# A change to a kernel

A Trainium2 kernel in raw Bass. Each change is traced through the code before it is run; then its result is given, and at the end why.

## The inputs

From the reference program:

~~~python
kernel_name = 'mk_cond_resid_d4_seqx_r4_9d0153'
~~~

The reference program's inputs, by name, type and shape:

~~~text
x: float32 [32, 64, 1024]
itok_B_78_3631: int32 [32]
itok_B_0_15: int32 [32]
itok_B_1_14: int32 [32]
itok_B_2_6: int32 [32]
L0_cond_log_dt: float32 [64]
L0_cond_C: float32 [64, 64, 2]
L0_cond_log_A_real: float32 [64, 64]
L0_cond_A_imag: float32 [64, 64]
L0_cond_D: float32 [64]
L1_cond_weight: float32 [16, 1024, 1024]
L2_cond_weight: float32 [16, 1024, 1024]
L3_cond_W_gate: float32 [2752, 1024]
L3_cond_W_up: float32 [2752, 1024]
L3_cond_W_down: float32 [1024, 2752]
L3_cond_A_gate: float32 [1, 16, 16, 1024]
L3_cond_B_gate: float32 [1, 16, 2752, 16]
L3_cond_A_up: float32 [1, 16, 16, 1024]
L3_cond_B_up: float32 [1, 16, 2752, 16]
L3_cond_A_down: float32 [1, 16, 16, 2752]
L3_cond_B_down: float32 [1, 16, 1024, 16]
~~~

## The kernel

This version passes the check below. Parts that the changes do not touch are left out, as marked.

~~~python
import math
from contextlib import ExitStack
import concourse.bass as bass
from concourse import mybir
F32 = mybir.dt.float32
F32R = mybir.dt.float32r
I32 = mybir.dt.int32
ALU = mybir.AluOpType
ACT = mybir.ActivationFunctionType
P = 128
B, H, L = 32, 64, 1024
LT = L // P
ROWS = B * H
NS = 64
KB = 32
KPAD = P + L
# ... lines 17 to 23 stand in the diff
NPICK = 16
STEPS = (B + NPICK) // 2
SPARE = 3
ROOM = STEPS + 2
assert STEPS % 2 == 0 and ROOM <= B
FF = 2752
FT = -(-FF // P)
F0 = 12
F1 = FT - F0
TILE = 512
NTILE = ROWS // TILE
TB = TILE // H
R = 16
NPAN = 2 + 2 * F0 + 1 + LT + 2 * F1 + 1 + LT
RAW = 4
PANB = 12
AD0 = 2 + 2 * F0
GU1 = AD0 + 1 + LT
AD1 = GU1 + 2 * F1
# ... lines 43 to 48 stand in the diff
PI = float.fromhex("0x1.921fb4p+1")
TWO_PI = 2 * math.pi
TWO_PI_1 = 6.28125
TWO_PI_2 = round((TWO_PI - TWO_PI_1) * 2 ** 19) / 2 ** 19
# ... lines 53 to 56 left out
def build(nc, ins, out):
    with ExitStack() as ctx:
        sem = lambda name: ctx.enter_context(nc.semaphore(name))
        def sb(stack, name, shape, dt=F32):
            return stack.enter_context(nc.sbuf_tensor(name, shape, dt))
        kpad = nc.dram_tensor("kpad", [H, KPAD], F32).ap()
        lora_a = nc.dram_tensor("picked_a", [NTILE, 2, P, TB, LT * R], F32).ap()
        lora_ad = nc.dram_tensor("picked_ad", [NTILE, P, TB, FT * R], F32).ap()
        lora_b = nc.dram_tensor("picked_b", [NTILE, 2 * FT, P, P], F32).ap()
        lora_bd = nc.dram_tensor("picked_bd", [NTILE, LT, P, P], F32).ap()
# ... lines 67 to 81 stand in the diff
            lenf = sb(s, "lenf", [P, B])
            lpos = sb(s, "lpos", [P, LT])
            lmask = sb(s, "lmask", [P, LT, B])
            kk = sb(s, "kk", [P, 2 * KB])
            quarter = sb(s, "quarter", [P, 4])
            ex = sb(s, "ex", [P, 12, H])
            exi = sb(s, "exi", [P, 2, H], I32)
            dta = sb(s, "dta", [P, 2, H])
            ct = sb(s, "ct", [P, 2, H])
            ang = sb(s, "ang", [P, CH, 2 * KB])
            turn = sb(s, "turn", [P, CH, 2 * KB])
            mag = sb(s, "mag", [P, CH, 2 * KB])
            red = sb(s, "red", [P, CH, 2 * KB])
            red2 = sb(s, "red2", [P, CH, KB])
            sin1 = sb(s, "sin1", [P, CH, 2 * KB])
            sin2 = sb(s, "sin2", [P, CH, KB])
            ge = sb(s, "ge", [P, CH, 2 * KB])
            ksb = sb(s, "ksb", [KB, CH, KB])
            zrow = sb(s, "zrow", [H, P])
            masked = sb(s, "masked", [P, 2, 2, LT, B])
            picki = sb(s, "picki", [2, B], I32)
            tri = sb(s, "tri", [2, B, B])
            seqs = sb(s, "seqs", [2, B])
# ... lines 105 to 132 stand in the diff
        consts = sem("consts")
        zero_set = sem("zero_set")
        zero_out = sem("zero_out")
# ... lines 136 to 138 left out
        u_in = [sem(f"u_in{i}") for i in range(2)]
# ... lines 140 to 148 left out
        k_out = sem("k_out")
        conv_done = sem("conv_done")
        conv_free = sem("conv_free")
        x1_done = sem("x1_done")
        w_in = [sem(f"w_in{i}") for i in range(WC)]
        table_ready = sem("table_ready")
        ident_set = sem("ident_set")
        mask_set = sem("mask_set")
        w_hi = sem("w_hi")
        w_lo = sem("w_lo")
# ... lines 159 to 163 left out
        step_added = sem("step_added")
        lora_out = sem("lora_out")
        raw_in = [sem(f"raw_in{i}") for i in range(RAW)]
        hi_ready = sem("hi_ready")
        lo_ready = sem("lo_ready")
        panel_done = sem("panel_done")
        rows_done = sem("rows_done")
        xh_ready = sem("xh_ready")
        xl_ready = sem("xl_ready")
# ... lines 173 to 177 left out
        act_ready = sem("act_ready")
        d_added = sem("d_added")
        y_out = sem("y_out")
        block = ctx.enter_context(nc.Block())
        PAIRS = H // 2
# ... lines 183 to 185 left out
            return ps[:, i, :]
        @block.sync
        def _(sp):
# ... lines 189 to 227 stand in the diff
                count = sp.value_load(turns[layer:layer + 1, 0:1], min_val=B // 4, max_val=STEPS // 2)
                with sp.Fori(0, count) as it:
                    for half in range(2):
                        pick = sp.value_load(table[layer:layer + 1, 0, bass.ds(it * 2 + half, 1)],
                                             min_val=0, max_val=NPICK - 1)
                        for c in range(WC):
# ... lines 234 to 240 stand in the diff
            def room(count):
                sp.wait_ge(lo_ready, count + 1)
            def load_adapter(n, count, t, k):
                room(count)
                load(n, count, lora_a[bass.ds(t, 1), k].rearrange("t p b w -> (t p) (b w)"))
            def load_down_adapter(n, t, first, tiles):
                room(t * NPAN + n)
                sp.dma_start(raw[:, n % RAW, 0:TB * tiles * R].rearrange("p (b w) -> p b w", b=TB),
                             lora_ad[bass.ds(t, 1), :, :, first * R:(first + tiles) * R]
                             .rearrange("t p b w -> (t p) b w")).then_inc(raw_in[n % RAW], 32)
            def load_gate_up(n, t, j, pan):
                room(t * NPAN + j * 4 + n)
# ... lines 253 to 260 stand in the diff
                for k in range(2):
                    load_gate_up(2 + k, t, 0, k)
                with sp.Fori(0, F0 // 2 - 1) as j:
# ... lines 264 to 268 left out
                for o in range(LT):
                    room(t * NPAN + (AD0 + 1 + o))
                    load(AD0 + 1 + o, 0, ins["wd0"][o])
                for k in range(2):
                    load_gate_up(GU1 + k, t, 0, 2 * F0 + k)
                with sp.Fori(0, F1 // 2 - 1) as j:
                    for k in range(4):
                        load_gate_up(GU1 + 2 + k, t, j, j * 4 + (2 * F0 + 2 + k))
                for k in range(2):
                    load_gate_up(AD1 - 2 + k, t, 0, 2 * FT - 2 + k)
                load_down_adapter(AD1, t, F0, F1)
                for o in range(LT):
                    room(t * NPAN + (AD1 + 1 + o))
# ... lines 282 to 287 stand in the diff
        def _(pool):
            pool.memset(zrow[:], 0.0).then_inc(zero_set, 1)
            pool.iota(kk[:, 0:KB], pattern=[[1, KB]], base=0, channel_multiplier=0,
                      allow_small_or_imprecise_dtypes=True).then_inc(consts, 1)
            pool.iota(kk[:, KB:2 * KB], pattern=[[KB, KB]], base=0, channel_multiplier=0,
                      allow_small_or_imprecise_dtypes=True).then_inc(consts, 1)
            pool.iota(lpos[:], pattern=[[P, LT]], base=0, channel_multiplier=1,
# ... lines 295 to 302 left out
            pool.iota(seqs[:], pattern=[[1, B]], base=0, channel_multiplier=0,
                      allow_small_or_imprecise_dtypes=True).then_inc(consts, 1)
            pool.iota(steps[:], pattern=[[1, ROOM]], base=0, channel_multiplier=0,
                      allow_small_or_imprecise_dtypes=True).then_inc(consts, 1)
            for k in range(2):
                pool.iota(spare[:, k].rearrange("l (t u) -> l t u", u=2), pattern=[[0, ROOM // 2], [2 - k, 2]],
                          base=B, channel_multiplier=0,
                          allow_small_or_imprecise_dtypes=True).then_inc(consts, 1)
            pool.memset(X[:, B:B + SPARE], 0.0).then_inc(consts, 1)
# ... lines 312 to 322 stand in the diff
                    pool.dma_start(lora_ad[tile, :, b].rearrange("t p w -> (t p) w"),
                                   ins["lora_ad"][one].rearrange("a p w -> (a p) w")).then_inc(lora_out, 16)
                    pool.dma_start(lora_b[tile, :, b * R:(b + 1) * R].rearrange("t a r w -> (t a) (r w)"),
# ... lines 326 to 331 stand in the diff
            pool.affine_select(out=ident[:], in_=ident[:], compare_op=ALU.not_equal, fill=1.0, base=0,
                               pattern=[[-1, P]], channel_multiplier=1).then_inc(ident_set, 1)
            pool.wait_ge(rows_done, 1)
            pool.memset(lora_mask, 0.5).then_inc(mask_set, 1)
            pool.wait_ge(mask_set, 1)
            pool.affine_select(out=lora_mask, in_=lora_mask, compare_op=ALU.is_ge, fill=0.0, base=0,
                               pattern=[[-R, TB], [0, H]], channel_multiplier=1).then_inc(mask_set, 1)
# ... lines 339 to 349 stand in the diff
            nc.scalar.activation(ex[:, 8:10], ex[:, 8:10], ACT.Sin).then_inc(half_sin, 1)
            def sines(c):
                act.wait_ge(mag_arg, c + 1)
                nc.scalar.activation(mag[:], mag[:], ACT.Exp).then_inc(exp_done, 1)
                act.wait_ge(sin_arg, c + 1)
                nc.scalar.activation(sin1[:], red[:], ACT.Sin).then_inc(sin_done, 1)
                nc.scalar.activation(sin2[:], red2[:], ACT.Sin).then_inc(sin_done, 1)
            def kernel_out(c):
                act.wait_ge(kmm_done, c + 1)
                if not isinstance(c, int) or c > 0:
                    act.wait_ge(k_out, c * 16)
                nc.scalar.activation(ksb[:], ps[0:KB, KBANK, :].rearrange("a (c b) -> a c b", c=CH),
                                     ACT.Copy).then_inc(k_copied, 1)
                act.wait_ge(k_ready, c + 1)
                dst = kpad[bass.ds(c * CH, CH), P:KPAD].rearrange("c (a b) -> a c b", a=KB)
                act.dma_start(dst, ksb[:]).then_inc(k_out, 16)
            sines(0)
            kernel_out(0)
            with act.Fori(1, NCHUNK) as c:
                sines(c)
                kernel_out(c)
            def cut_chunk(g, c):
                act.wait_ge(w_in[c], (g + 1) * 16)
                act.wait_ge(chunk_done, g * WC + (c + 1))
                nc.scalar.activation(wh[:, c], W[:, c], ACT.Copy).then_inc(w_hi, 1)
            def copy_product(g, half, o):
                act.wait_ge(chunk_done, g * WC + (2 * o + 2 + WC))
                nc.scalar.activation(prod[:, half, o * WN:(o + 1) * WN], bank(2 * half + o),
                                     ACT.Copy).then_inc(prod_copied, 1)
            def step_rows_hi(s, half, added):
                seqs = [act.value_load(table[layer:layer + 1, 1 + k, bass.ds(s, 1)],
                                       min_val=0, max_val=B + SPARE - 1) for k in range(2)]
                act.wait_ge(step_added, added)
                for k, seq in enumerate(seqs):
                    nc.scalar.activation(rh[:, half, :, k * H:(k + 1) * H],
                                         X[:, bass.ds(seq, 1)].rearrange("p a l h -> p (a l) h"),
                                         ACT.Copy).then_inc(rows_hi, 1)
            def picked_turn(it, base, first):
                for half in range(2):
                    s = it * 2 + half
                    g = base + s
                    lag = not (first and half == 0)
                    cut_chunk(g, 0)
# ... lines 393 to 401 stand in the diff
            base = 0
            for layer in range(2):
                count = act.value_load(turns[layer:layer + 1, 0:1], min_val=B // 4, max_val=STEPS // 2)
                step_rows_hi(0, 0, base + 2)
                picked_turn(0, base, True)
                with act.Fori(1, count) as it:
                    picked_turn(it, base, False)
                base = base + count * 2
                copy_product(base - 1, 1, 0)
                copy_product(base - 1, 1, 1)
            def come(n, t, j=0):
                act.wait_ge(raw_in[n % RAW], (t * (NPAN // RAW) + j + (n // RAW + 1)) * 32)
                act.wait_ge(panel_done, t * NPAN + j * 4 + (n + 1))
            def cut(n, blocks, t, j=0):
                come(n, t, j)
                nc.scalar.activation(ph[:, n % 2, 0:blocks * P], raw[:, n % RAW, 0:blocks * P],
                                     ACT.Copy).then_inc(hi_ready, 1)
            def cut_adapter(n, blocks, t):
                come(n, t)
                nc.scalar.activation(
                    ph[:, n % 2, 0:blocks * P].rearrange("p (k b r) -> p b k r", b=TB, r=R),
# ... lines 423 to 437 stand in the diff
                cut(3, LT + 1, t)
                with act.Fori(0, F0 // 2 - 1) as j:
                    for k in range(2):
# ... lines 441 to 453 left out
                with act.Fori(0, F1 // 2 - 1) as j:
# ... lines 455 to 465 left out
                cut_rows((t + 1) % NTILE)
# ... lines 467 to 471 left out
        def _(dve):
            V = nc.vector
            linked = [0]
            def link(ins, before=0):
                linked[0] += 1
                ins.then_inc(dve_link, 1)
                dve.wait_ge(dve_link, before + linked[0])
            def round_turns(t, before=0):
                link(V.tensor_scalar_add(t, t, MAGIC), before)
                link(V.tensor_scalar_add(t, t, -MAGIC), before)
# ... lines 482 to 488 left out
                for d in (5040, 720, 120, 24, 6, 2, 1):
                    link(V.scalar_tensor_tensor(out=q, in0=q, scalar=1 / d, in1=r, op0=ALU.add, op1=ALU.mult))
                link(V.tensor_scalar(two, n, 127.0, float(2 ** 23), ALU.add, ALU.mult))
# ... lines 492 to 497 stand in the diff
            two = exi[:, 0:2].bitcast(F32)
            expm1_of(par[:, 0:2], ex[:, 0:2], ex[:, 2:4], ex[:, 4:6], exi[:, 0:2])
            tt(ex[:, 6:8], ex[:, 4:6], two, ALU.mult)
            tt(ex[:, 6:8], ex[:, 6:8], two, ALU.add)
            link(V.tensor_scalar(ex[:, 6], ex[:, 6], -1.0, None, ALU.mult))
            ar, dt, ai = ex[:, 6], ex[:, 7], par[:, 2]
            tt(dta[:, 0], ar, dt, ALU.mult)
            tt(dta[:, 1], ai, dt, ALU.mult)
            expm1_of(dta[:, 0], ex[:, 0], ex[:, 1], ex[:, 2], exi[:, 0])
            one = exi[:, 0].bitcast(F32)
            tt(ex[:, 2], ex[:, 2], one, ALU.mult)
            link(V.scalar_tensor_tensor(out=ex[:, 3], in0=one, scalar=-1.0, in1=ex[:, 2],
# ... lines 510 to 561 left out
            def quarter_turns(c, before=0):
# ... lines 563 to 566 left out
                link(V.scalar_tensor_tensor(out=red2[:], in0=r, scalar=PI / 2, in1=turn[:, :, 0:KB],
                                            op0=ALU.add, op1=ALU.add), before)
                V.tensor_scalar(red2[:], red2[:], PI, -PI, ALU.min, ALU.max).then_inc(sin_arg, 1)
            def powers(c, before=0):
                dve.wait_ge(exp_done, c + 1)
                dve.wait_ge(sin_done, c * 2 + 2)
                if not isinstance(c, int):
# ... lines 574 to 577 left out
                tt(sin2[:], sin2[:], mag[:, :, KB:2 * KB], ALU.mult, before)
                V.tensor_tensor(out=sin1[:, :, KB:2 * KB], in0=sin1[:, :, KB:2 * KB],
                                in1=over_k(ct[:, 0], c, KB), op=ALU.mult)
                tt(sin2[:], sin2[:], over_k(ct[:, 1], c, KB), ALU.mult, before)
                V.tensor_tensor(out=ge[:, :, KB:2 * KB], in0=sin1[:, :, KB:2 * KB], in1=sin2[:],
                                op=ALU.add).then_inc(ge_ready, 1)
            def add_d(c):
                dve.wait_ge(k_copied, c + 1)
                V.tensor_tensor(out=ksb[0:1, :, 0:1], in0=ksb[0:1, :, 0:1],
                                in1=drow[0:1, bass.ds(c * CH, CH)].unsqueeze(2), op=ALU.add).then_inc(k_ready, 1)
            def add_conv(c, i):
                q = c * (CH // 2) + i
                dve.wait_ge(conv_done, q + 1)
                mi = masked[:, i % 2].rearrange("p e l b -> p e (l b)")
                V.tensor_tensor(out=mi, in0=bank(i % CONVB).rearrange("p (e w) -> p e w", e=2),
# ... lines 593 to 607 stand in the diff
            pick, rank, floor, odd, even, step = (pk[:, i] for i in range(6))
            link(V.tensor_copy(pick, picki[:]))
            tt(pair[:], of_b(pick), over_b(pick, B), ALU.is_equal)
            tt(pair[:], pair[:], tri[:], ALU.mult)
            link(V.reduce_sum(rank, pair[:], axis=mybir.AxisListType.X))
            link(V.tensor_scalar(floor, rank, 0.5, -0.25, ALU.mult, ALU.add))
            round_turns(floor)
            link(V.scalar_tensor_tensor(out=odd, in0=floor, scalar=-2.0, in1=rank, op0=ALU.mult, op1=ALU.add))
            link(V.tensor_scalar(even, odd, -1.0, 1.0, ALU.mult, ALU.add))
            tt(pair[:], of_b(pick), over_b(pick, B), ALU.is_gt)
            tt(pair[:], pair[:], over_b(even, B), ALU.mult)
            link(V.reduce_sum(step, pair[:], axis=mybir.AxisListType.X))
            tt(step, step, floor, ALU.add)
            link(V.reduce_max(found[:, 0, 0:1], step, axis=mybir.AxisListType.X))
# ... lines 622 to 636 stand in the diff
            V.tensor_copy(table[:], found[:, 2:5]).then_inc(table_ready, 1)
            setup_links = linked[0]
            with dve.Fori(0, NCHUNK - 1) as c:
                linked[0] = setup_links
                before = c * CHUNK_LINKS
                add_conv(c, 0)
                phases(c + 1, before)
                add_conv(c, 1)
                add_conv(c, 2)
                quarter_turns(c + 1, before)
                add_conv(c, 3)
                powers(c + 1, before)
# ... lines 649 to 651 left out
                add_conv(c, 6)
                add_conv(c, 7)
                assert linked[0] - setup_links == CHUNK_LINKS
# ... lines 655 to 662 stand in the diff
                V.tensor_tensor(out=wl[:, c], in0=W[:, c], in1=wh[:, c].bitcast(F32),
                                op=ALU.subtract).then_inc(w_lo, 1)
            def place(s, k):
                return dve.value_load(table[layer:layer + 1, 1 + k, bass.ds(s, 1)],
                                      min_val=0, max_val=B + SPARE - 1)
            def step_rows_lo(s, g, half):
                for k in range(2):
                    seq = place(s, k)
                    dve.wait_ge(rows_hi, (g + layer) * 2 + (k + 1))
                    mine = slice(k * H, (k + 1) * H)
                    V.tensor_tensor(out=rl[:, half, :, mine],
                                    in0=X[:, bass.ds(seq, 1)].rearrange("p a l h -> p (a l) h"),
                                    in1=rh[:, half, :, mine].bitcast(F32), op=ALU.subtract).then_inc(rows_cut, 1)
            def add_step(s, g):
                for k in range(2):
                    seq = place(s, k)
                    dve.wait_ge(turned, g + 1)
                    rows = X[:, bass.ds(seq, 1)].rearrange("p a l h -> p (a l) h")
                    ins_ = V.tensor_tensor(out=rows, in0=ps[:, TURN:TURN + 2].rearrange(
                        "p c (l w) -> p (c l) w", w=2 * H)[:, :, k * H:(k + 1) * H], in1=rows, op=ALU.add)
                ins_.then_inc(step_added, 1)
            dve.wait_ge(table_ready, 1)
            base = 0
            for layer in range(2):
                count = dve.value_load(turns[layer:layer + 1, 0:1], min_val=B // 4, max_val=STEPS // 2)
                step_rows_lo(0, base, 0)
                for half in range(2):
                    for c in range(WC):
                        cut_chunk(base + half, c)
                    if half == 1:
                        add_step(0, base)
                    step_rows_lo(half + 1, base + (half + 1), 1 - half)
                with dve.Fori(1, count) as it:
                    for half in range(2):
                        s = it * 2 + half
                        for c in range(WC):
                            cut_chunk(base + s, c)
                        add_step(s - 1, base + s - 1)
                        step_rows_lo(s + 1, base + s + 1, 1 - half)
# ... lines 702 to 709 stand in the diff
                V.tensor_tensor(out=pl[:, n % 2, 0:blocks * P], in0=raw[:, n % RAW, 0:blocks * P],
                                in1=ph[:, n % 2, 0:blocks * P].bitcast(F32),
                                op=ALU.subtract).then_inc(lo_ready, 1)
            def cut_adapter(n, blocks, t):
                dve.wait_ge(hi_ready, t * NPAN + (n + 1))
                way = dict(b=TB, r=R)
                V.tensor_tensor(
                    out=pl[:, n % 2, 0:blocks * P].rearrange("p (k b r) -> p b k r", **way),
                    in0=raw[:, n % RAW, 0:blocks * P].rearrange("p (b k r) -> p b k r", **way),
# ... lines 719 to 729 stand in the diff
                V.tensor_tensor(out=part, in0=prod, in1=mask, op=ALU.mult)
                V.tensor_tensor(out=tmh[:, k], in0=prod, in1=mask, op=ALU.mult).then_inc(th_ready, 1)
                dve.wait_ge(th_ready, t * 3 + (count + 1))
                V.tensor_tensor(out=tml[:, k], in0=part, in1=tmh[:, k].bitcast(F32),
                                op=ALU.subtract).then_inc(t_ready, 1)
            def hidden(pair, at, n, t, j=0):
                count, two_ = t * FT + j * 2 + (pair + 1), pair % 2
                dve.wait_ge(panel_done, t * NPAN + j * 4 + (n + 3))
                dve.wait_ge(sig_ready, count)
                V.tensor_tensor(out=hid[two_], in0=hid[two_], in1=bank(GATE[two_]),
                                op=ALU.mult).then_inc(silu_ready, 1)
                dve.wait_ge(silu_ready, count)
                one = bass.ds(j * 2 + at, 1) if not isinstance(j, int) else slice(at, at + 1)
                hi, lo = acth[:, one].rearrange("p a w -> p (a w)"), actl[:, one].rearrange("p a w -> p (a w)")
                V.tensor_tensor(out=hi, in0=hid[two_], in1=bank(GATE[two_] + 1), op=ALU.mult)
                V.tensor_tensor(out=hid[two_], in0=hid[two_], in1=bank(GATE[two_] + 1),
                                op=ALU.mult).then_inc(hid_ready, 1)
                dve.wait_ge(hid_ready, count)
                V.tensor_tensor(out=lo, in0=hid[two_], in1=hi.bitcast(F32),
                                op=ALU.subtract).then_inc(act_ready, 1)
            def down(o, n, t):
# ... lines 751 to 760 stand in the diff
                cut(3, LT + 1, t)
                adapter(1, 1, 1, BANK_AD, t)
                with dve.Fori(0, F0 // 2 - 1) as j:
# ... lines 764 to 781 left out
                with dve.Fori(0, F1 // 2 - 1) as j:
# ... lines 783 to 794 left out
                cut_rows((t + 1) % NTILE, t + 2)
# ... lines 796 to 802 left out
        def _(pe):
            mm = nc.tensor.matmul
            def kernels(c):
                pe.wait_ge(ge_ready, c + 1)
                if not isinstance(c, int):
                    pe.wait_ge(k_copied, c)
                for h in range(CH):
                    last = mm(ps[0:KB, KBANK, h * KB:(h + 1) * KB], lhsT=ge[:, h, KB:2 * KB],
                              rhs=ge[:, h, 0:KB], start=True, stop=True)
                last.then_inc(kmm_done, 1)
# ... lines 813 to 825 stand in the diff
                                      lhsT=tile[:, d * P:(d + 1) * P], rhs=rows[:, 0:n],
                                      start=d == 0, stop=d == LT - 1)
                    last.then_inc(conv_done, 1)
            kernels(0)
            with pe.Fori(0, NCHUNK - 1) as c:
# ... lines 831 to 835 left out
            for g in range(4):
                convolve(NCHUNK - 1, g)
            def chunk(g, half, c):
                pe.wait_ge(w_lo, g * WC + (c + 1 + WC))
                to = bank(2 * half + c // 2)
                for k in range(WK):
                    at = (c % 2) * WK + k
                    first, end = at == 0, at == LT - 1
                    mm(to, lhsT=rh[:, half, at], rhs=wh[:, c, k], start=first, stop=False)
                    mm(to, lhsT=rh[:, half, at], rhs=wl[:, c, k], start=False, stop=False)
                    last = mm(to, lhsT=rl[:, half, at], rhs=wh[:, c, k], start=False, stop=end)
                last.then_inc(chunk_done, 1)
            def turn_product(g, half):
                pe.wait_ge(prod_copied, g * 2 + 2)
                pe.wait_ge(step_added, g + 2)
                for o in range(LT):
                    last = nc.tensor.transpose(ps[:, TURN + o // 4, (o % 4) * P:(o % 4 + 1) * P],
                                               prod[:, half, o * P:(o + 1) * P], ident[:])
                last.then_inc(turned, 1)
            def picked_turn(it, base, first):
                for half in range(2):
# ... lines 857 to 865 stand in the diff
            pe.wait_ge(table_ready, 1)
            base = 0
            for layer in range(2):
                count = pe.value_load(turns[layer:layer + 1, 0:1], min_val=B // 4, max_val=STEPS // 2)
                picked_turn(0, base, True)
                with pe.Fori(1, count) as it:
# ... lines 872 to 885 stand in the diff
                    mm(bank(bk), lhsT=wh, rhs=ml, start=False, stop=False)
                    last = mm(bank(bk), lhsT=wl, rhs=mh, start=False, stop=end)
                last.then_inc(panel_done, 1)
            def gate_up(pair, n, t, j=0):
                for k in range(2):
# ... lines 891 to 898 stand in the diff
                        gate_up(k, 2 + 2 * k, t, j)
                done = lambda k: t * FT + (k + 1)
                panel(AD0, BANK_AD, F0, acth, actl, t, stop=False,
                      ready={0: done(F0 - 3), F0 - 2: done(F0 - 2), F0 - 1: done(F0 - 1)})
                for o in range(LT):
                    panel(AD0 + 1 + o, DOWN[o % 3], F0, acth, actl, t)
                with pe.Fori(0, F1 // 2) as j:
                    for k in range(2):
                        gate_up(k, GU1 + 2 * k, t, j)
                panel(AD1, BANK_AD, F1, acth, actl, t, start=False,
                      ready={0: done(FT - 3), F1 - 2: done(FT - 2), F1 - 1: done(FT - 1)})
                for o in range(LT):
                    panel(AD1 + 1 + o, DOWN[o % 3], F1, acth, actl, t,
                          extra=((tmh[:, 0], tml[:, 0]), (t_ready, t * 3 + 3)))
def kernel(**inputs):
    import numpy as np
# ... lines 915 to 922 stand in the diff
    picked = lambda w: w.reshape(NPICK, 2, WN, 2, WK, P).transpose(0, 1, 3, 5, 4, 2).reshape(
        NPICK, WC, P, WK, WN)
    pad = FT * P - FF
    tiles = lambda w: np.pad(w, ((0, pad), (0, 0))).reshape(FT, P, LT, P).transpose(0, 3, 2, 1)
    wgu = np.stack([tiles(f["L3_W_gate"]), tiles(f["L3_W_up"])], axis=1).reshape(2 * FT, P, LT * P)
    wd = np.pad(f["L3_W_down"], ((0, 0), (0, pad))).reshape(LT, P, FT, P).transpose(0, 3, 2, 1)
    la = lambda a: a[0].reshape(16, R, LT, P).transpose(0, 3, 2, 1).reshape(16, P, LT * R)
    lad = np.pad(f["L3_A_down"][0], ((0, 0), (0, 0), (0, pad))).reshape(16, R, FT, P)
    lb = lambda b: np.pad(b[0], ((0, 0), (0, pad), (0, 0))).reshape(16, FT, P, R).transpose(0, 1, 3, 2)
    arrays = {
        "u": u,
        "urev": u[::-1],
        "params": np.concatenate([params, params]),
        "D": f["L0_D"].reshape(1, H),
        "length": f["itok_B_78_3631"].reshape(1, B),
        "ids": np.concatenate([f["itok_B_0_15"], f["itok_B_1_14"], f["itok_B_2_6"]]).reshape(1, 3 * B),
# ... lines 939 to 941 left out
        "wd0": wd[:, :, :F0].reshape(LT, P, F0 * P),
        "wd1": wd[:, :, F0:].reshape(LT, P, F1 * P),
        "lora_a": np.stack([la(f["L3_A_gate"]), la(f["L3_A_up"])], axis=1),
        "lora_ad": lad.transpose(0, 3, 2, 1).reshape(16, P, FT * R),
        "lora_b": np.stack([lb(f["L3_B_gate"]), lb(f["L3_B_up"])], axis=2).reshape(16, 2 * FT, R, P),
        "lora_bd": f["L3_B_down"][0].reshape(16, LT, P, R).transpose(0, 1, 3, 2),
# ... lines 948 to 950 left out
    ins = {k: nc.dram_tensor("in_" + k, v.shape, mybir.dt.from_np(v.dtype), kind="ExternalInput").ap()
# ... lines 952 to 957 left out
~~~

## The check

Each version is built for the chip and then run in the instruction-level simulator with its race detector on. The run must end, and the outputs must be finite and agree with the reference within bounds. A version can fail by a data race, a semaphore race, a deadlock, NaN or inf, wrong values, a read of memory that it has not written, or a refusal by the build. The simulator fills memory that was never written with NaN and refuses most reads of bytes that still belong to an earlier tile.

## Change 1, to the kernel above

~~~diff
--- before.py
+++ after.py
@@ -17,7 +17,6 @@
 CH = 16
 NCHUNK = H // CH
 TG = 4
-UG = 8
 WC = 4
 WK = LT // 2
 WN = L // 2
@@ -43,6 +42,7 @@
 GATE = (0, 2)
 DOWN = (4, 5, 7)
 BANK_A, BANK_AD = 7, 6
+GATHERED = TB * 5 * 16
 TURN = 4
 CHUNK_LINKS = 13
 assert NPAN % RAW == 0 and F0 % 2 == 0 and F1 % 2 == 0
@@ -67,15 +67,16 @@
         X = sb(ctx, "X", [P, B + SPARE, LT, H])
         hid = [X[:, B + k].rearrange("p l h -> p (l h)") for k in range(2)]
         lora_mask = X[:, B + 2].rearrange("p l h -> p (l h)").rearrange("p (b h) -> p b h", h=H)
+        region = nc.sbuf_base
+        REGION = 100 * 1024
         early = ExitStack()
-        ids = sb(early, "ids", [1, 3 * B], I32)
         table = sb(early, "table", [2, 3, ROOM], I32)
         turns = sb(early, "turns", [2, 1], I32)
         tick = sb(early, "tick", [1, 8])
         with ExitStack() as s:
             toep = sb(s, "toep", [P, 2, TG, L])
-            u = sb(s, "u", [P, 2, UG, LT, B])
-            urev = sb(s, "urev", [P, 2, UG, LT, B])
+            u = sb(s, "u", [P, 2, TG, LT, B])
+            urev = sb(s, "urev", [P, 2, TG, LT, B])
             par = sb(s, "par", [P, 5, H])
             drow = sb(s, "drow", [1, H])
             leni = sb(s, "leni", [P, B], I32)
@@ -105,28 +106,32 @@
             steps = sb(s, "steps", [2, ROOM])
             spare = sb(s, "spare", [2, 2, ROOM])
             pk = sb(s, "pk", [2, 6, B])
-            pair = sb(s, "pair", [2, B, B])
-            hit = sb(s, "hit", [2, 2, ROOM, B])
+            pair = red[0:2].rearrange("l c k -> l (c k)").rearrange("l (a b) -> l a b", b=B)
+            hit = [t[0:2].rearrange("l c k -> l (c k)")[:, 0:ROOM * B].rearrange("l (a b) -> l a b", b=B)
+                   for t in (ang, turn)]
+            assert nc.sbuf_base <= region + REGION
             found = sb(s, "found", [2, 5, ROOM])
         with ExitStack() as s:
-            W = sb(s, "W", [P, WC, WK, WN])
+            ident = sb(s, "ident", [P, P])
             wh = sb(s, "wh", [P, WC, WK, WN], F32R)
             wl = sb(s, "wl", [P, WC, WK, WN], F32R)
             rh = sb(s, "rh", [P, 2, LT, 2 * H], F32R)
             rl = sb(s, "rl", [P, 2, LT, 2 * H], F32R)
             prod = sb(s, "prod", [2 * H, 2, L])
-            ident = sb(s, "ident", [P, P])
+            sb(s, "gap", [P, (region + REGION - nc.sbuf_base) // 4])
+            W = sb(s, "W", [P, WC, WK, WN])
         early.close()
         with ExitStack() as s:
+            tmh = sb(s, "tmh", [P, 2, TILE], F32R)
+            tml = sb(s, "tml", [P, 2, TILE], F32R)
+            ph = sb(s, "ph", [P, 2, PANB * P], F32R)
             xh = sb(s, "xh", [P, LT, TILE], F32R)
             xl = sb(s, "xl", [P, LT, TILE], F32R)
             acth = sb(s, "acth", [P, F0, TILE], F32R)
             actl = sb(s, "actl", [P, F0, TILE], F32R)
+            assert nc.sbuf_base == region + REGION
             raw = sb(s, "raw", [P, RAW, PANB * P])
-            ph = sb(s, "ph", [P, 2, PANB * P], F32R)
             pl = sb(s, "pl", [P, 2, PANB * P], F32R)
-            tmh = sb(s, "tmh", [P, 2, TILE], F32R)
-            tml = sb(s, "tml", [P, 2, TILE], F32R)
         ps = ctx.enter_context(nc.psum_tensor("ps", [P, 8, 512], F32))
         par_in = sem("par_in")
         ids_in = sem("ids_in")
@@ -189,39 +194,38 @@
             sp.dma_start(par[:], ins["params"]).then_inc(par_in, 16)
             sp.dma_start(drow[:], ins["D"]).then_inc(par_in, 16)
             sp.dma_start(leni[:], ins["length"].to_broadcast([P, B])).then_inc(par_in, 16)
-            sp.dma_start(ids[:], ins["ids"]).then_inc(ids_in, 16)
             sp.dma_start(picki[:], ins["ids"][:, 0:2 * B].rearrange("o (l b) -> (o l) b", l=2)
                          ).then_inc(ids_in, 16)
             sp.wait_ge(zero_set, 1)
             sp.dma_start(kpad[:, 0:P], zrow[:]).then_inc(zero_out, 16)
             def load_inputs(g, i):
-                sp.dma_start(u[:, i], ins["u"][:, bass.ds(g * UG, UG)]).then_inc(u_in[i], 16)
-                sp.dma_start(urev[:, i], ins["urev"][:, bass.ds(g * UG, UG)]).then_inc(u_in[i], 16)
+                chans = bass.ds(g * TG, TG)
+                sp.dma_start(urev[:, i], ins["urev"][:, chans]).then_inc(u_in[i], 16)
+                sp.dma_start(u[:, i], ins["u"][:, chans]).then_inc(u_in[i], 16)
             def load_toeplitz(g, i):
                 base = kpad[bass.ds(g * TG, TG), 1:1 + L]
-                dims = [[1, P], [KPAD, TG], [1, L]]
-                src = bass.AP(tensor=base.tensor, offset=base.offset, ap=dims)
+                src = bass.AP(tensor=base.tensor, offset=base.offset, ap=[[1, P], [KPAD, TG], [1, L]])
                 sp.dma_start(toep[:, i], src).then_inc(toep_in[i], 16)
+            def reload(c, k):
+                g = c * (CH // TG) + k
+                sp.wait_ge(x1_done, (g - 1) * (TG // 2))
+                load_inputs(g, k % 2)
+                sp.wait_ge(conv_done, (g - 1) * (TG // 2))
+                load_toeplitz(g, k % 2)
             load_inputs(0, 0)
             load_inputs(1, 1)
             sp.wait_ge(zero_out, 16)
-            for i in range(2):
-                sp.wait_ge(k_out, 16)
-                load_toeplitz(i, i)
+            sp.wait_ge(k_out, 16)
+            load_toeplitz(0, 0)
+            load_toeplitz(1, 1)
             with sp.Fori(0, NCHUNK - 1) as c:
-                for i in range(2):
-                    sp.wait_ge(conv_done, c * (CH // 2) + (i + 1) * (TG // 2))
-                    load_toeplitz(c * 4 + 2 + i, i)
-                for i in range(2):
-                    sp.wait_ge(x1_done, c * (CH // 2) + (i + 1) * (UG // 2))
-                    load_inputs(c * 2 + 2 + i, i)
-                    sp.wait_ge(conv_done, c * (CH // 2) + (i + 3) * (TG // 2))
-                    if i == 0:
-                        sp.wait_ge(k_out, c * 16 + 32)
-                    load_toeplitz(c * 4 + 4 + i, i)
-            for i in range(2):
-                sp.wait_ge(conv_done, (NCHUNK - 1) * (CH // 2) + (i + 1) * (TG // 2))
-                load_toeplitz(4 * NCHUNK - 2 + i, i)
+                reload(c, 2)
+                reload(c, 3)
+                sp.wait_ge(k_out, c * 16 + 32)
+                reload(c, 4)
+                reload(c, 5)
+            reload(NCHUNK - 1, 2)
+            reload(NCHUNK - 1, 3)
             sp.wait_ge(table_ready, 1)
             before = 0
             for layer, w in enumerate((ins["w1"], ins["w2"])):
@@ -234,7 +238,7 @@
                             sp.wait_ge(w_lo, (it * 2 + (before + half)) * WC + (c + 1))
                             sp.dma_start(W[:, c], w[bass.ds(pick, 1), c].rearrange("a p i o -> (a p) i o")
                                          ).then_inc(w_in[c], 16)
-                before = count * 2
+                before = before + count * 2
             def load(n, count, src, at=0, incs=32):
                 width = src.shape[-1]
                 sp.dma_start(raw[:, n % RAW, at:at + width], src).then_inc(raw_in[n % RAW], incs)
@@ -253,8 +257,8 @@
                 load(n, 0, ins["wgu"][bass.ds(pan, 1)].rearrange("a p w -> (a p) w"), incs=16)
                 load(n, 0, lora_b[bass.ds(t, 1), bass.ds(pan, 1)].rearrange("t a p w -> (t a p) w"),
                      at=LT * P, incs=16)
-            sp.wait_ge(lora_out, NTILE * TB * 16 * 5)
-            sp.wait_ge(rows_done, 1)
+            sp.wait_ge(w_lo, before * WC + WC)
+            sp.wait_ge(lora_out, GATHERED)
             load_adapter(0, 0, 0, 0)
             load_adapter(1, 1, 0, 1)
             with sp.Fori(0, NTILE) as t:
@@ -282,6 +286,7 @@
                     load(AD1 + 1 + o, 0, ins["wd1"][o], incs=16)
                     load(AD1 + 1 + o, 0, lora_bd[bass.ds(t, 1), o].rearrange("t p w -> (t p) w"),
                          at=F1 * P, incs=16)
+                sp.wait_ge(lora_out, ((t + 1) % NTILE + 1) * GATHERED)
                 for k in range(2):
                     load_adapter(NPAN + k, t * NPAN + (NPAN + k), (t + 1) % NTILE, k)
         @block.gpsimd
@@ -312,11 +317,12 @@
             pool.wait_ge(consts, 15)
             pool.affine_select(out=tri[:], in_=tri[:], compare_op=ALU.is_ge, fill=0.0, base=-1,
                                pattern=[[1, B], [-1, B]], channel_multiplier=0).then_inc(consts, 1)
-            pool.wait_ge(ids_in, 32)
-            with pool.Fori(0, NTILE) as t:
+            def gather(t):
+                tile = bass.ds(t, 1)
                 for b in range(TB):
-                    pick = pool.value_load(ids[0:1, bass.ds(t * TB + (2 * B + b), 1)], min_val=0, max_val=15)
-                    one, tile = bass.ds(pick, 1), bass.ds(t, 1)
+                    pick = pool.value_load(ins["ids"][0:1, bass.ds(t * TB + (2 * B + b), 1)],
+                                           min_val=0, max_val=NPICK - 1)
+                    one = bass.ds(pick, 1)
                     for k in range(2):
                         pool.dma_start(lora_a[tile, k, :, b].rearrange("t p w -> (t p) w"),
                                        ins["lora_a"][one, k].rearrange("a p w -> (a p) w")).then_inc(lora_out, 16)
@@ -326,6 +332,13 @@
                                    ins["lora_b"][one].rearrange("a n r w -> (a n) (r w)")).then_inc(lora_out, 16)
                     pool.dma_start(lora_bd[tile, :, b * R:(b + 1) * R].rearrange("t a r w -> (t a) (r w)"),
                                    ins["lora_bd"][one].rearrange("a n r w -> (a n) (r w)")).then_inc(lora_out, 16)
+            def store(t):
+                for k in range(2):
+                    pool.wait_ge(d_added, t * (2 * LT) + (LT + (k + 1) * LT // 2))
+                    mine = slice(k * LT // 2, (k + 1) * LT // 2)
+                    pool.dma_start(out[bass.ds(t, 1), :, :, mine].rearrange("t p b l h -> (t p) b l h"),
+                                   X[:, bass.ds(t * TB, TB), mine]).then_inc(y_out, 16)
+            gather(0)
             pool.wait_ge(step_added, 2)
             pool.memset(ident[:], 0.0).then_inc(ident_set, 1)
             pool.wait_ge(ident_set, 1)
@@ -339,11 +352,12 @@
             pool.wait_ge(mask_set, 2)
             pool.affine_select(out=lora_mask, in_=lora_mask, compare_op=ALU.is_ge, fill=0.0, base=R - 1,
                                pattern=[[R, TB], [0, H]], channel_multiplier=-1).then_inc(mask_set, 1)
-            with pool.Fori(0, NTILE) as t:
-                pool.wait_ge(d_added, t * (2 * LT) + 2 * LT)
-                pool.dma_start(out[bass.ds(t, 1)].rearrange("t p b l h -> (t p) b l h"),
-                               X[:, bass.ds(t * TB, TB)]).then_inc(y_out, 16)
-            pool.wait_ge(y_out, 16 * NTILE)
+            with pool.Fori(0, NTILE - 1) as t:
+                gather(t + 1)
+                store(t)
+            store(NTILE - 1)
+            pool.wait_ge(lora_out, NTILE * GATHERED)
+            pool.wait_ge(y_out, 32 * NTILE)
         @block.scalar
         def _(act):
             act.wait_ge(half_arg, 1)
@@ -393,9 +407,9 @@
                     if lag:
                         copy_product(g - 1, 1 - half, 0)
                     cut_chunk(g, 1)
-                    cut_chunk(g, 2)
                     if lag:
                         copy_product(g - 1, 1 - half, 1)
+                    cut_chunk(g, 2)
                     cut_chunk(g, 3)
                     step_rows_hi(s + 1, 1 - half, g + 2)
             act.wait_ge(table_ready, 1)
@@ -423,15 +437,16 @@
                     raw[:, n % RAW, 0:blocks * P].rearrange("p (b k r) -> p b k r", b=TB, r=R),
                     ACT.Copy).then_inc(hi_ready, 1)
             def cut_rows(t):
-                nc.scalar.activation(xh[:].rearrange("p l (b h) -> p b l h", h=H),
-                                     X[:, bass.ds(t * TB, TB)], ACT.Copy).then_inc(xh_ready, 1)
+                for mine in (slice(0, LT // 2), slice(LT // 2, LT)):
+                    nc.scalar.activation(xh[:, mine].rearrange("p l (b h) -> p b l h", h=H),
+                                         X[:, bass.ds(t * TB, TB), mine], ACT.Copy).then_inc(xh_ready, 1)
             def sigmoid(pair, n, t, j=0):
                 act.wait_ge(panel_done, t * NPAN + j * 4 + (n + 3))
                 nc.scalar.activation(hid[pair % 2], bank(GATE[pair % 2]),
                                      ACT.Sigmoid).then_inc(sig_ready, 1)
-            act.wait_ge(rows_done, 1)
             cut_adapter(0, LT, 0)
             cut_adapter(1, LT, 0)
+            act.wait_ge(step_added, base + 2)
             cut_rows(0)
             with act.Fori(0, NTILE) as t:
                 cut(2, LT + 1, t)
@@ -492,6 +507,7 @@
             def tt(out_, a, b, op, before=0):
                 link(V.tensor_tensor(out=out_, in0=a, in1=b, op=op), before)
             V.memset(tick[:, 0:1], 0.0).then_inc(conv_free, CONVB)
+            V.memset(tick[:, 1:2], 0.0).then_inc(w_lo, WC)
             link(V.memset(ex[:], 0.0))
             dve.wait_ge(par_in, 48)
             dve.wait_ge(consts, 9)
@@ -593,15 +609,15 @@
                                 in1=lmask[:].rearrange("p l b -> p (l b)").unsqueeze(1)
                                 .to_broadcast([P, 2, LT * B]), op=ALU.mult).then_inc(conv_free, 1)
                 dve.wait_ge(conv_free, q + (CONVB + 1))
-                chan = 2 * (i % (UG // 2))
+                group, chan = i // (TG // 2) % 2, 2 * (i % (TG // 2))
                 V.tensor_tensor(out=X[:, 0:B].rearrange("p b l h -> p h l b")[:, bass.ds(c * CH + 2 * i, 2)],
-                                in0=masked[:, i % 2], in1=u[:, i // (UG // 2), chan:chan + 2],
+                                in0=masked[:, i % 2], in1=u[:, group, chan:chan + 2],
                                 op=ALU.add).then_inc(x1_done, 1)
             phases(0)
             quarter_turns(0)
             powers(0)
             add_d(0)
-            dve.wait_ge(ids_in, 32)
+            dve.wait_ge(ids_in, 16)
             dve.wait_ge(consts, 16)
             over_b = lambda a, n: a.unsqueeze(1).to_broadcast([2, n, B])
             of_b = lambda a: a.unsqueeze(2).to_broadcast([2, B, B])
@@ -622,15 +638,16 @@
             link(V.tensor_scalar(found[:, 0, 0:1], found[:, 0, 0:1], 0.5, 0.75, ALU.mult, ALU.add))
             round_turns(found[:, 0, 0:1])
             link(V.tensor_copy(turns[:], found[:, 0, 0:1]))
-            tt(hit[:, 1], over_b(step, ROOM), steps[:].unsqueeze(2).to_broadcast([2, ROOM, B]), ALU.is_equal)
-            tt(hit[:, 0], hit[:, 1], over_b(even, ROOM), ALU.mult)
-            tt(hit[:, 1], hit[:, 1], over_b(odd, ROOM), ALU.mult)
-            link(V.reduce_sum(found[:, 0:2], hit[:], axis=mybir.AxisListType.X))
-            tt(pair[:, 0:ROOM], hit[:, 0], over_b(pick, ROOM), ALU.mult)
+            tt(hit[1], over_b(step, ROOM), steps[:].unsqueeze(2).to_broadcast([2, ROOM, B]), ALU.is_equal)
+            tt(hit[0], hit[1], over_b(even, ROOM), ALU.mult)
+            tt(hit[1], hit[1], over_b(odd, ROOM), ALU.mult)
+            for k in range(2):
+                link(V.reduce_sum(found[:, k], hit[k], axis=mybir.AxisListType.X))
+            tt(pair[:, 0:ROOM], hit[0], over_b(pick, ROOM), ALU.mult)
             link(V.reduce_sum(found[:, 2], pair[:, 0:ROOM], axis=mybir.AxisListType.X))
             for k in range(2):
-                tt(hit[:, k], hit[:, k], over_b(seqs[:], ROOM), ALU.mult)
-            link(V.reduce_sum(found[:, 3:5], hit[:], axis=mybir.AxisListType.X))
+                tt(hit[k], hit[k], over_b(seqs[:], ROOM), ALU.mult)
+                link(V.reduce_sum(found[:, 3 + k], hit[k], axis=mybir.AxisListType.X))
             link(V.tensor_scalar(found[:, 0:2], found[:, 0:2], -1.0, 1.0, ALU.mult, ALU.add))
             tt(found[:, 0:2], found[:, 0:2], spare[:], ALU.mult)
             tt(found[:, 3:5], found[:, 3:5], found[:, 0:2], ALU.add)
@@ -655,8 +672,9 @@
             for i in range(CH // 2):
                 add_conv(NCHUNK - 1, i)
             dve.wait_ge(x1_done, PAIRS)
-            V.memset(tick[:, 1:2], 0.0).then_inc(w_lo, WC)
             V.memset(tick[:, 2:3], 0.0).then_inc(chunk_done, WC)
+            V.memset(tick[:, 4:5], 0.0).then_inc(panel_done, 2)
+            V.memset(tick[:, 5:6], 0.0).then_inc(lo_ready, RAW)
             V.memset(tick[:, 3:4], 0.0).then_inc(step_added, 2)
             def cut_chunk(g, c):
                 dve.wait_ge(w_hi, g * WC + (c + 1))
@@ -702,8 +720,6 @@
                 base = base + count * 2
                 add_step(count * 2 - 1, base - 1)
             dve.wait_ge(step_added, base + 2)
-            V.memset(tick[:, 4:5], 0.0).then_inc(panel_done, 2)
-            V.memset(tick[:, 5:6], 0.0).then_inc(lo_ready, RAW)
             V.memset(tick[:, 6:7], 0.0).then_inc(rows_done, 1)
             def cut(n, blocks, t, j=0):
                 dve.wait_ge(hi_ready, t * NPAN + j * 4 + (n + 1))
@@ -719,11 +735,14 @@
                     in1=ph[:, n % 2, 0:blocks * P].bitcast(F32).rearrange("p (k b r) -> p b k r", **way),
                     op=ALU.subtract).then_inc(lo_ready, 1)
             def cut_rows(t, count):
-                dve.wait_ge(xh_ready, count)
                 way = dict(h=H)
-                V.tensor_tensor(out=xl[:].rearrange("p l (b h) -> p b l h", **way), in0=X[:, bass.ds(t * TB, TB)],
-                                in1=xh[:].bitcast(F32).rearrange("p l (b h) -> p b l h", **way),
-                                op=ALU.subtract).then_inc(xl_ready, 1)
+                for k in range(2):
+                    dve.wait_ge(xh_ready, count * 2 + (k - 1))
+                    mine = slice(k * LT // 2, (k + 1) * LT // 2)
+                    V.tensor_tensor(out=xl[:, mine].rearrange("p l (b h) -> p b l h", **way),
+                                    in0=X[:, bass.ds(t * TB, TB), mine],
+                                    in1=xh[:, mine].bitcast(F32).rearrange("p l (b h) -> p b l h", **way),
+                                    op=ALU.subtract).then_inc(xl_ready, 1)
             def adapter(k, count, n, bk, t):
                 dve.wait_ge(panel_done, t * NPAN + (n + 3))
                 mask, prod, part = lora_mask.rearrange("p b h -> p (b h)"), bank(bk), hid[count % 2]
@@ -751,10 +770,10 @@
                 dve.wait_ge(panel_done, t * NPAN + (n + 3))
                 rows = X[:, bass.ds(t * TB, TB), o]
                 V.tensor_tensor(out=rows, in0=bank(DOWN[o % 3]).rearrange("p (b h) -> p b h", h=H), in1=rows, op=ALU.add).then_inc(d_added, 1)
-            dve.wait_ge(mask_set, 3)
             cut_adapter(0, LT, 0)
             cut_adapter(1, LT, 0)
             cut_rows(0, 1)
+            dve.wait_ge(mask_set, 3)
             with dve.Fori(0, NTILE) as t:
                 cut(2, LT + 1, t)
                 adapter(0, 0, 0, BANK_A, t)
@@ -813,13 +832,13 @@
             def convolve(c, g):
                 half = g // 2
                 pe.wait_ge(toep_in[g % 2], (c * 2 + (half + 1)) * 16)
-                pe.wait_ge(u_in[half], (c + 1) * 32)
+                pe.wait_ge(u_in[g % 2], (c * 2 + (half + 1)) * 32)
                 for i in range(2):
                     pair = 2 * g + i
                     pe.wait_ge(conv_free, c * (CH // 2) + (pair + 1))
                     for e in range(2):
                         tile = toep[:, g % 2, 2 * i + e]
-                        rows = urev[:, half, (pair % 4) * 2 + e].rearrange("p l b -> p (l b)")
+                        rows = urev[:, g % 2, 2 * i + e].rearrange("p l b -> p (l b)")
                         for d in range(LT):
                             n = (LT - d) * B
                             last = mm(ps[:, pair % CONVB, (e + 1) * LT * B - n:(e + 1) * LT * B],
@@ -857,9 +876,9 @@
                     g = base + it * 2 + half
                     pe.wait_ge(rows_cut, (g + layer) * 2 + 2)
                     chunk(g, half, 0)
-                    chunk(g, half, 1)
                     if not (first and half == 0):
                         turn_product(g - 1, 1 - half)
+                    chunk(g, half, 1)
                     chunk(g, half, 2)
                     chunk(g, half, 3)
             pe.wait_ge(ident_set, 2)
@@ -872,14 +891,14 @@
                     picked_turn(it, base, False)
                 base = base + count * 2
                 turn_product(base - 1, 1)
-            def panel(n, bk, blocks, hi, lo, t, j=0, start=True, stop=True, extra=None, ready=None):
+            def panel(n, bk, blocks, hi, lo, t, j=0, start=True, stop=True, extra=None, ready=None, sem=act_ready):
                 pe.wait_ge(lo_ready, t * NPAN + j * 4 + (n + RAW + 1))
                 moving = [(hi[:, k], lo[:, k]) for k in range(blocks)] + ([extra[0]] if extra else [])
                 for k, (mh, ml) in enumerate(moving):
                     if extra and k == blocks:
                         pe.wait_ge(*extra[1])
                     if ready and k in ready:
-                        pe.wait_ge(act_ready, ready[k])
+                        pe.wait_ge(sem, ready[k])
                     wh, wl = ph[:, n % 2, k * P:(k + 1) * P], pl[:, n % 2, k * P:(k + 1) * P]
                     first, end = start and k == 0, stop and k == len(moving) - 1
                     mm(bank(bk), lhsT=wh, rhs=mh, start=first, stop=False)
@@ -891,8 +910,7 @@
                     panel(n + k, GATE[pair % 2] + k, LT, xh, xl, t, j,
                           extra=((tmh[:, k], tml[:, k]), (t_ready, t * 3 + (k + 1))))
             with pe.Fori(0, NTILE) as t:
-                pe.wait_ge(xl_ready, t + 1)
-                panel(0, BANK_A, LT, xh, xl, t)
+                panel(0, BANK_A, LT, xh, xl, t, ready={0: t * 2 + 1, LT // 2: t * 2 + 2}, sem=xl_ready)
                 panel(1, BANK_AD, LT, xh, xl, t)
                 with pe.Fori(0, F0 // 2) as j:
                     for k in range(2):
@@ -915,8 +933,7 @@
     import concourse.bacc as bacc
     from concourse.bass_utils import run_bass_kernel_spmd
     f = {k.replace("_cond", ""): np.asarray(v) for k, v in inputs.items()}
-    x = f["x"].reshape(B, H, LT, P)
-    u = x.transpose(3, 1, 2, 0)
+    u = f["x"].reshape(B, H, LT, P).transpose(3, 1, 2, 0)
     state = [f["L0_log_A_real"].T, np.broadcast_to(f["L0_log_dt"][None, :], (NS, H)), f["L0_A_imag"].T,
              f["L0_C"][:, :, 0].T, f["L0_C"][:, :, 1].T]
     params = np.stack(state, axis=1)
~~~

### Trace

1. The hunks, in order.
 - UG is removed; GATHERED = TB*5*16 is added.
 - SBUF: `ids` goes; `region`/`REGION` are added; u and urev shrink to TG groups; `pair` and `hit` become views of red, ang and turn; W moves to region+100 KiB behind a gap; the third phase is reordered so that raw begins at region+100 KiB.
 - SP: new `reload`; `before` accumulates; the raw loads wait on w_lo and a partial lora_out.
 - Pool: ids are read from DRAM; `gather` and `store` run per tile.
 - ACT, DVE, PE: copy_product and turn_product move; row cuts come in halves; tick memsets move; panel 0 waits on xl_ready.

2. Third-phase space. TB = 512/64 = 8. tmh and tml 8192, ph 12288, xh and xl 32768, acth and actl 49152: the sum is 102400 = REGION, so the equality assert holds. raw is 24576 and pl 12288, ending at region+139264. X is 35*8*64*4 = 71680, so the end is 210944 of about 212992 (208 KiB). The set of tensors is the old one, so the peak does not grow.

3. First-phase space. toep 32768, u and urev 16384, par through quarter 3120, ex 3072, exi/dta/ct 1536, ang/turn/mag/red 16384, red2 2048, sin1 4096, sin2 2048, ge 4096, ksb 2048, zrow 512, masked 4096, picki 128, tri 4096, seqs 128. With ROOM = 26, steps 104, spare 208, pk 768, early 348. The total is 97988, below 102400 with room for padding. The assert holds and `found` (520) fits too.

4. Does an early W load hit live bytes? The w_lo seed now comes first in DVE, so W loads start after table_ready and the last reload, while convolutions still run. W begins at region+102400, past every first-phase tensor. wh and wl do overlie first-phase tensors, toep among them, but ACT's `cut_chunk` waits on chunk_done, seeded after `dve.wait_ge(x1_done, PAIRS)`. This closes.

5. The views. red gives 16*64 = 1024 = 32*32 elements; ang and turn need 832 of 1024. ACT's Sin read of red is finished by `dve.wait_ge(sin_done, c * 2 + 2)` in powers(0). Later DVE writers follow linked instructions. ids_in now gets one DMA, and the wait is 16. The reduces have shape [2,26,32] to [2,26].

6. reload. c=0, k=2: g=2, x1_done >= 2 frees u and urev slot 0; conv_done >= 2 frees toep slot 0. c=1 covers groups 6..9, c=2 covers 10..13, then 14 and 15. PE waits `u_in[g % 2]` at (2c+half+1)*32, the matching load count. The k_out wait for chunk c+1 comes after groups 4c+2 and 4c+3 are loaded, so all of chunk c can finish without it. No cycle is visible. The DVE index i=5 gives group 0, chan 2, matching PE local group 2, slot 0.

7. Step reordering. turn_product(g-1) needs prod_copied 2g. ACT's second copy follows cut_chunk(g,1), which needs chunk_done g*4+2, and with the seed of 4 that is step g-1's chunk 1. It does not need the chunk PE is delaying. step_added g+1 is step g-2's add. This does not deadlock.

8. raw over W. Total w_lo is 4 + 4*steps, and SP waits `before * WC + WC` with `before` now the total; so DVE, and through w_hi ACT, has finished W. ph overlies wh: ACT's last copy_product waits all chunks of the last step through chunk_done before cut_adapter(0), and matmuls complete in order. pl overlies W chunk 3, already consumed. xh waits `step_added, base + 2`.

9. Half-tile rows. Tile t: xh_ready 2t+1 and 2t+2; DVE with count t+1 waits exactly these; PE waits xl_ready 2t+1 at k=0 and 2t+2 at k=4. The counts agree. The store waits d_added 16t+12 and 16t+16, and y_out ends at 32*4 = 128. These agree.

10. Pool's ids. `pool.value_load(ins["ids"][0:1, ...])` reads DRAM instead of SBUF. The bytes are an input, so they exist. Whether the builder accepts a DRAM operand there, the Trainium skill does not say; nothing printed refuses it.

11. The lora_out counts. Each b issues two lora_a, one lora_ad, one lora_b and one lora_bd, 16 each: 8*5*16 = 640 per tile. Before, SP waited only for the grand total, 2560. Now it waits for 640, then `((t + 1) % NTILE + 1) * GATHERED`: 1280, 1920, 2560, and 640 again.

12. Can a later gather's increments meet an earlier wait? Pool runs gather(0), then waits on step_added, ident_set, rows_done and mask_set, then gather(1). None of those waits is on lora_out, and rows_done descends only from DVE's steps. So tile 1's 40 DMAs may be issued while a tile 0 DMA is still in flight, and both increment lora_out. SP's 640 is not ordered before gather(1): SP's wait follows the last w_lo, and rows_done does not depend on SP passing it.

13. Does Pool's queue save it? The Trainium skill's DMA page says that a DMA runs on engines which finish independently, that two DMAs through one engine are not ordered in completion, and that two in flight on one semaphore can satisfy a wait before the first has landed. So 640 can be made up partly of tile 1 increments. In practice gather(0) was issued much earlier, so values are probably right in a timed run; the ordering is still absent.

14. The middle trip. gather(2) is issued after store(0) waits d_added 16. That proves SP passed 640. The last wait of 640 is harmless after 2560. The only Pool wait on lora_out is the final total. The other in-flight load streams keep separate semaphores per slot (raw_in, u_in, w_in), and lora_out does not.

15. Weighing. Layout, deadlock and index checks close; the DRAM value_load stays unknown. The fault found is one semaphore counted in partial totals across overlapping DMA batches, present on every schedule as a missing order and met first at `sp.wait_ge(lora_out, GATHERED)`. The forecast is a semaphore race; the remaining doubt is whether the detector treats Pool's single queue as ordered.

Verdict before the run: it fails with a semaphore race (chance of passing: 34 in 100).

### Result

The version failed with a semaphore race.

~~~text
SemaphoreRace: Pool (I-1188) increments semaphore 139:lora_out from 640 to 656 and is not ordered after SP (I-423)'s wait for it >= 640, which can be met by Pool (I-855) (incremented it to 16), Pool (I-860) (incremented it to 32), Pool (I-865) (incremented it to 48), Pool (I-870) (incremented it to 64), Pool (I-875) (incremented it to 80), Pool (I-893) (incremented it to 96), Pool (I-898) (incremented it to 112), Pool (I-903) (incremented it to 128), Pool (I-908) (incremented it to 144), Pool (I-913) (incremented it to 160), Pool (I-931) (incremented it to 176), Pool (I-936) (incremented it to 192), Pool (I-941) (incremented it to 208), Pool (I-946) (incremented it to 224), Pool (I-951) (incremented it to 240), Pool (I-969) (incremented it to 256), Pool (I-974) (incremented it to 272), Pool (I-979) (incremented it to 288), Pool (I-984) (incremented it to 304), Pool (I-989) (incremented i
~~~

## Trying a fix

Step 12 found this: Pool's I-1188, raising lora_out from 640 to 656, is gather(1)'s first increment, against SP I-423's wait for 640. Pool must wait for each finished batch before the next; the message is cut within its list.

~~~diff
--- before.py
+++ after.py
@@ -354,4 +354,5 @@
                                pattern=[[R, TB], [0, H]], channel_multiplier=-1).then_inc(mask_set, 1)
             with pool.Fori(0, NTILE - 1) as t:
+                pool.wait_ge(lora_out, t * GATHERED + GATHERED)
                 gather(t + 1)
                 store(t)
~~~

Pool now waits for 640, 1280 and 1920 before issuing gather(1), gather(2) and gather(3). Each new increment is therefore ordered after every increment that SP's matching wait counts, even though SP may pass its wait later. The awaited DMAs are already issued and depend on no later Pool work, so no deadlock appears. No space or total changes. A hidden race in left-out lines of the later tiles is the main remaining risk. Chance of passing: 87 in 100.

The patched version passed the check.

The run confirms that one Pool wait removes the reported race and that no other fault shows in this check; the patched version was not run on a chip. It cures the fault: a count of 640 can now come from finished batches alone. It gives up overlap between `gather(0)` and `gather(1)`. One semaphore per tile would be another repair, and would keep that overlap.

## Why change 1 failed

For a wait for at least a count, a later increment is safe when it is ordered after that wait, or after the increments that the wait counted; either order is enough. Pool's queue orders the issue of its DMAs, not their completion. Before the change SP waited once for the grand total, 2560, so no increment lay beyond its wait.

A run on a chip could go wrong: the Trainium skill's DMA page says that transfers finish independently, and that two in flight on one semaphore can pass a wait before the first has landed. SP could then load stale `picked_a`. The long gap before `gather(1)` makes it unlikely; not run.

The trace in hindsight. Steps 11 to 13 decided it: 640 per tile, no edge from SP's wait to Pool before `gather(1)`, and no order of completion from Pool's queue. Step 10's open doubt is settled as far as the build goes: the DRAM `value_load` was accepted. Step 15's doubt about Pool's single queue is settled too: the detector did not take queue order as ordering these increments.

To carry over. When one wait for a total becomes waits for partial totals on a shared DMA semaphore, check that each later batch is issued only after something that proves either that the earlier wait has passed or that the batch it counts has landed.
